# A change to a kernel

A Trainium2 kernel in raw Bass. Each change is traced through the code before it is run; then its result is given, and at the end why.

## The inputs

From the reference program:

~~~python
kernel_name = 'mk_perceiver_d2_seqx_r4_2e2080'
~~~

The reference program's inputs, by name, type and shape:

~~~text
x: float32 [1, 256, 512]
ctx_2048: float32 [1, 4096, 512]
L0_xattn_Wq: float32 [512, 512]
L0_xattn_Wk: float32 [512, 512]
L0_xattn_Wv: float32 [512, 512]
L0_attn_Wq: float32 [512, 512]
L0_attn_bq: float32 [512]
L0_attn_Bq: float32 [16, 512]
L0_attn_Aq: float32 [512, 16]
L0_attn_Wk: float32 [512, 512]
L0_attn_bk: float32 [512]
L0_attn_Bk: float32 [16, 512]
L0_attn_Ak: float32 [512, 16]
L0_attn_Wv: float32 [512, 512]
L0_attn_bv: float32 [512]
L0_attn_Bv: float32 [16, 512]
L0_attn_Av: float32 [512, 16]
L0_attn_Wo: float32 [512, 512]
L0_attn_bo: float32 [512]
L0_attn_Bo: float32 [16, 512]
L0_attn_Ao: float32 [512, 16]
L0_ffn_gate_w: float32 [16, 512]
L0_ffn_w_gate: float32 [16, 512, 352]
L0_ffn_w_up: float32 [16, 512, 352]
L0_ffn_w_down: float32 [16, 352, 512]
L0_ffn_ws_gate: float32 [512, 704]
L0_ffn_ws_up: float32 [512, 704]
L0_ffn_ws_down: float32 [704, 512]
L1_xattn_wq: float32 [512, 512]
L1_xattn_bq: float32 [512]
L1_xattn_wkv: float32 [1024, 512]
L1_xattn_bkv: float32 [1024]
L1_xattn_wp: float32 [512, 512]
L1_xattn_bp: float32 [512]
L1_attn_wq: float32 [512, 512]
L1_attn_wk: float32 [512, 128]
L1_attn_wv: float32 [512, 128]
L1_attn_wo: float32 [512, 512]
L1_ffn_wg: float32 [32, 512]
L1_ffn_w1: float32 [32, 512, 192]
L1_ffn_v1: float32 [32, 512, 192]
L1_ffn_w2: float32 [32, 192, 512]
~~~

## The kernel

This version passes the check below. Parts that the changes do not touch are left out, as marked.

~~~python
from contextlib import ExitStack
import concourse.bass as bass
import numpy as np
from concourse import mybir
F32 = mybir.dt.float32
F32R = mybir.dt.float32r
F16 = mybir.dt.float16
BF16 = mybir.dt.bfloat16
I32 = mybir.dt.int32
ALU = mybir.AluOpType
ACT = mybir.ActivationFunctionType
AX = mybir.AxisListType.X
P = 128
D = 512
NC = D // P
L = 256
NT = L // P
M = 4096
MT = M // P
# ... lines 20 to 23 left out
def stage_setup(nc, ctx, A):
# ... lines 25 to 27 left out
    g.xnT = ctx.enter_context(nc.sbuf_tensor("x_norm_T", [P, NC, L], F32))
    g.ident = ctx.enter_context(nc.sbuf_tensor("ident", [P, P], F32))
    g.ident16 = ctx.enter_context(nc.sbuf_tensor("ident16", [P, P], F16))
    g.ones = ctx.enter_context(nc.sbuf_tensor("ones", [P, P], F32))
    g.zeros = ctx.enter_context(nc.sbuf_tensor("zeros", [P, 512], BF16))
    g.neg_half = ctx.enter_context(nc.sbuf_tensor("neg_half", [P, 64], F32))
    g.psum = ctx.enter_context(nc.psum_tensor("psum", [P, 8, 512], F32))
    g.bank = [g.psum[:, i, :] for i in range(8)]
    g.norms = 0
    g.step, g.var_ready, g.rstd_ready, g.normed, g.turned = (
        ctx.enter_context(nc.semaphore("norm_" + n)) for n in ("step", "var_ready", "rstd_ready", "normed", "turned"))
    loaded = ctx.enter_context(nc.semaphore("x_loaded"))
    cleared = ctx.enter_context(nc.semaphore("ident_cleared"))
    made = ctx.enter_context(nc.semaphore("ident_made"))
    with nc.semaphore("first_of_stages") as first:
        g.stage_semaphores = range(first.num, 256)
    with nc.Block() as block:
        @block.sync
        def _(sp):
            sp.dma_start(g.x[:, :, :], A["x"]).then_inc(loaded, 16)
            sp.wait_ge(loaded, 16)
        @block.gpsimd
        def _(pool):
# ... lines 51 to 55 left out
            pool.affine_select(out=g.ident[:, :], in_=g.ident[:, :], compare_op=ALU.not_equal, fill=1.0,
                               base=0, pattern=[[-1, P]], channel_multiplier=1).then_inc(made, 1)
# ... lines 58 to 70 left out
            def _(sp):
                if i:
                    sp.sem_clear(g.stage_semaphores)
                prefetch(sp)
# ... lines 75 to 90 left out
            def _(pool):
                pool.wait_ge(g.var_ready, i + 1)
                pool.tensor_tensor(rstd[:, :], veps[:, :], g.neg_half[:, 0:NT], ALU.pow).then_inc(g.rstd_ready, 1)
            @block.tensor
            def _(pe):
                pe.wait_ge(g.normed, NT * (i + 1))
                for c in range(NC):
                    for t in range(NT):
                        last = pe.transpose(g.bank[c // 2][:, (c % 2) * L + t * P:(c % 2) * L + (t + 1) * P],
                                            g.xn[:, t, c * P:(c + 1) * P], g.ident[:, :])
                    if c % 2:
                        last.then_inc(g.turned, 1)
            @block.scalar
            def _(act):
                act.wait_ge(g.turned, 2 * i + 2)
                act.activation(g.xnT[:, 2:4, :].rearrange("p c n -> p (c n)"), g.bank[1][:, :], ACT.Copy)
# ... lines 107 to 110 left out
        def _(sp):
            sp.dma_start(out, g.x[:, :, :]).then_inc(stored, 16)
            sp.wait_ge(stored, 16)
XH = 32
XHD = D // XH
# ... lines 116 to 118 left out
class WeightSplit:
    def __init__(self, nc, ctx, tag, src, raw, hi, lo):
        self.src, self.raw, self.hi, self.lo = src, raw, hi, lo
        self.loaded = [ctx.enter_context(nc.semaphore(f"{tag}loaded{c}")) for c in range(NC)]
# ... lines 123 to 149 left out
def stage_cross0(nc, g, A):
    with ExitStack() as ctx:
        def sb(name, shape, dt):
            return ctx.enter_context(nc.sbuf_tensor("x0_" + name, shape, dt))
        def sem(name):
            return ctx.enter_context(nc.semaphore("x0_" + name))
        HH, HP, HG = XH // 2, XH // 4, XH // 8
        HW = HH * XHD
        STEPS = 2 * MT
        SLOTS = 4
# ... lines 160 to 166 left out
        wq = sb("wq", [P, NC, D], F32)
        wq_loaded = sem("wq_loaded")
# ... lines 169 to 200 left out
        probs = sb("probs", [P, HG, 4 * L], F32)
# ... lines 202 to 204 left out
        (q_projected, q_squared, q_step, q_stacked, q_turned, q_placed, w_rounded, w_split) = (
            sem(n) for n in ("q_projected", "q_squared", "q_step", "q_stacked", "q_turned", "q_placed",
                             "w_rounded", "w_split"))
# ... lines 208 to 215 left out
        acc, s_bank, kv_bank, turn_bank = g.bank[0:2], g.bank[2:6], g.bank[6], g.bank[7]
# ... lines 217 to 228 left out
        with nc.Block() as block:
            @block.sync
            def _(sp):
                with sp.Fori(0, MT // SLOTS - 1) as i:
                    for u in range(SLOTS):
                        sp.wait_ge(ctx_split, 4 * i + u + 1)
                        load_context(sp, u, 4 * i + u + SLOTS)
                with sp.Fori(0, MT // SLOTS) as i:
                    for u in range(SLOTS):
                        sp.wait_ge(ctx_split, 4 * i + u + MT - SLOTS + 1)
                        load_context(sp, u, 4 * i + u)
            @block.gpsimd
            def _(pool):
                pool.memset(vals[:, :, :, XHD:XHD + 1], 1.0).then_inc(consts_ready, 1)
            @block.tensor
            def _(pe):
                def project(s, c, out, at):
                    a = [b[:, s, c * P:(c + 1) * P] for b in (ctx_hi, ctx_lo)]
                    w = [b[:, c, at:at + HW] for b in (w_hi, w_lo)]
                    return product3(pe, out, a, w, c == 0, c == NC - 1)
# ... lines 249 to 266 left out
                def score(n, s, half, grp):
                    pe.wait_ge(probs_ready, 4 * n + grp + 1)
                    for b in range(2):
                        for a in range(2):
                            rows = slice(64 * a, 64 * a + 64)
# ... lines 272 to 275 left out
                def weigh(n, s, grp):
                    pe.wait_ge(probs_ready, 4 * n + grp + 1 + 2)
                    for q in range(4):
                        at = (q % 2) * 2 * L + (q // 2) * L
                        last = pe.matmul(acc[grp // 2][32 * q:32 * q + XHD + 1, (grp % 2) * L:(grp % 2 + 1) * L],
                                         vals[:, s % 2, 4 * grp + q, :], probs[:, grp, at:at + L],
                                         start=False, stop=False, skip_group_check=True)
                    last.then_inc(pv_done, 1)
# ... lines 284 to 397 left out
            def _(dve):
# ... lines 399 to 418 left out
                def stack(n, s):
                    scale = rs[:, (s % 2) * HH:(s % 2 + 1) * HH].unsqueeze(2).to_broadcast([P, HH, XHD])
# ... lines 421 to 449 left out
                for t in range(NT):
                    scale = q_rs[:, t * XH:(t + 1) * XH].unsqueeze(2).to_broadcast([P, XH, XHD])
# ... lines 452 to 490 left out
            def _(act):
                for b in range(2):
                    act.activation(oT[:, 4 + 2 * b:6 + 2 * b, :].rearrange("p a n -> p (a n)"), acc[b],
                                   ACT.Copy).then_inc(oT_ready, 1)
            @block.tensor
            def _(pe):
                for i in range(2):
                    for t in range(NT):
                        for grp in range(4 * i, 4 * i + 4):
                            if i and t == 0 and grp % 2 == 0:
                                pe.wait_ge(oT_ready, grp // 2 - 1)
                            last = pe.transpose(g.bank[4 + 2 * t + i][:, (grp % 4) * P:(grp % 4 + 1) * P],
                                                oT[:, grp, t * P:(t + 1) * P], g.ident[:, :])
                        last.then_inc(oT_turned, 1)
# ... lines 505 to 520 left out
def attention_core(nc, g, tag, pairs, scale, q_of, k_of, pv_of, mask, outT):
    LAG, TAKE_LAG, S_BANKS, SLOTS = 4, 2, 4, 5
    items = pairs * NT
    with ExitStack() as ctx:
        def sb(name, shape, dt):
            return ctx.enter_context(nc.sbuf_tensor(tag + name, shape, dt))
        def sem(name):
            return ctx.enter_context(nc.semaphore(tag + name))
        masked = sb("masked", [P, SLOTS, 2, L], F32) if mask is not None else None
        probs = sb("probs", [P, SLOTS, 2, L], F32)
        probsT = sb("probsT", [P, 2, NT, 2, L], F32)
        peak = sb("peak", [P, items, 2], F32)
        shift = sb("shift", [P, items, 2], F32)
        total = sb("total", [P, items, 2], F32)
        inverse = sb("inverse", [P, items, 2], F32)
        (scores_ready, masked_ready, peak_ready, shift_ready, exps_ready, inverse_ready, probs_a_ready, probs_b_ready, turned,
         probsT_ready, pv_done) = (sem(n) for n in ("scores_ready", "masked_ready", "peak_ready", "shift_ready",
                                                    "exps_ready", "inverse_ready", "probs_a_ready", "probs_b_ready", "turned",
                                                    "probsT_ready", "pv_done"))
        with nc.Block() as block:
            @block.tensor
            def _(pe):
# ... lines 543 to 553 left out
                def values(p):
                    pe.wait_ge(probsT_ready, NT * p + NT)
                    for v, a, kt, o, start in pv_of(p):
                        last = pe.matmul(o, v, probsT[:, p % 2, kt, a, :], start=start, stop=True,
                                         skip_group_check=True)
# ... lines 559 to 614 left out
            def _(pool):
                for i in range(items):
                    pool.wait_ge(inverse_ready, i + 1)
                    pool.tensor_scalar(probs[:, i % SLOTS, 0, :], probs[:, i % SLOTS, 0, :],
                                       inverse[:, i, 0:1], None, ALU.mult).then_inc(probs_a_ready, 1)
            @block.scalar
            def _(act):
                def exps(i):
# ... lines 623 to 625 left out
                    for a in range(2):
                        s = (masked[:, i % SLOTS, a, :] if mask is not None
                             else g.bank[i % S_BANKS][:, a * L:(a + 1) * L])
                        act.activation(probs[:, i % SLOTS, a, :], s, ACT.Exp, bias=shift[:, i, a:a + 1],
                                       scale=scale, accum_out=total[:, i, a:a + 1]).then_inc(exps_ready, 1)
                def take(i):
                    p, t = i // 2, i % 2
                    act.wait_ge(turned, i + 1)
                    if p >= 2:
                        act.wait_ge(pv_done, p - 1)
                    act.activation(probsT[:, p % 2, :, :, t * P:(t + 1) * P],
                                   g.bank[4 + t][:, :].rearrange("p (k a n) -> p k a n", k=NT, a=2),
                                   ACT.Copy).then_inc(probsT_ready, 1)
# ... lines 639 to 643 left out
                act.wait_ge(pv_done, pairs)
                act.activation(outT[:, 2:4, :].rearrange("p c n -> p (c n)"), g.bank[7][:, :], ACT.Copy)
A_H, A_HD, RANK, LORA = 16, 32, 16, 0.5
def stage_attn0(nc, g, A):
    with ExitStack() as ctx:
        def sb(name, shape, dt):
            return ctx.enter_context(nc.sbuf_tensor("a0_" + name, shape, dt))
        def sem(name):
            return ctx.enter_context(nc.semaphore("a0_" + name))
# ... lines 653 to 657 left out
        qT = sb("qT", [P, NC, L], F32)
        k_pad = sb("k_pad", [P, A_H, L], F32)
        v = sb("v", [P, NT, D], F32)
        outT = sb("outT", [P, NC, L], F32)
        w_loaded = [sem("w_loaded_" + n) for n in names]
        down_loaded, up_loaded, low_made, low_cleared, pad_cleared, q_done, k_done, v_done, lowo_made = (
            sem(n) for n in ("down_loaded", "up_loaded", "low_made", "low_cleared", "pad_cleared", "q_done",
                             "k_done", "v_done", "lowo_made"))
        def prefetch(sp):
            sp.dma_start(down[:, :, :, :], A["a0_down"]).then_inc(down_loaded, 16)
            sp.dma_start(up[:, :, :], A["a0_up"]).then_inc(up_loaded, 16)
            for n in (1, 0, 2, 3):
                sp.dma_start(w[n][:, :, :], A["a0_w" + names[n] + "T"]).then_inc(w_loaded[n], 16)
        stage_layernorm(nc, g, "ln_a0_", prefetch)
        with nc.Block() as block:
            @block.gpsimd
            def _(pool):
                pool.memset(low[:, :, :], 1.0).then_inc(low_cleared, 1)
                pool.memset(k_pad[:, :, :], 0.0).then_inc(pad_cleared, 1)
            @block.tensor
            def _(pe):
# ... lines 679 to 686 left out
                for n in (1, 0):
# ... lines 688 to 693 left out
                    last.then_inc((q_done, k_done)[n], 1)
# ... lines 695 to 701 left out
                last.then_inc(v_done, 1)
            @block.vector
            def _(dve):
                dve.wait_ge(low_cleared, 1)
                dve.wait_ge(low_made, 1)
                for n in range(3):
                    dve.tensor_scalar(low[0:RANK, n, :], g.bank[n][0:RANK, 0:L], LORA, None,
                                      ALU.mult).then_inc(lowo_made, 1)
                dve.wait_ge(pad_cleared, 1)
                dve.wait_ge(k_done, 1)
# ... lines 712 to 717 left out
            def _(act):
                act.wait_ge(q_done, 1)
                for b in range(2):
                    act.activation(qT[:, 2 * b:2 * b + 2, :].rearrange("p c n -> p (c n)"), g.bank[4 + b][:, :],
                                   ACT.Copy)
                act.wait_ge(v_done, 1)
                for t in range(NT):
                    act.activation(v[:, t, :], g.bank[t][:, :], ACT.Copy)
        def pv_of(p):
            for kt in range(NT):
                for a in range(2):
                    h = 2 * p + a
                    m, j = h // 4, h % 4
                    yield (v[:, kt, h * A_HD:(h + 1) * A_HD], a, kt,
                           g.bank[6 + m // 2][32 * j:32 * j + 32, (m % 2) * L:(m % 2 + 1) * L], kt == 0)
        attention_core(nc, g, "a0c_", A_H // 2, A_HD ** -0.5,
                       lambda p, t: qT[:, p // 2, t * P:(t + 1) * P],
                       lambda p: k_pad[:, 2 * p:2 * p + 2, :].rearrange("p a n -> p (a n)"), pv_of, None, outT)
        low2, low2_made, out_done = sem("low2"), sem("low2_made"), sem("out_done")
        with nc.Block() as block:
            @block.tensor
            def _(pe):
                for c in range(NC):
                    last = pe.matmul(g.bank[0][0:RANK, 0:L], down[:, c, 3, :], outT[:, c, :],
                                     start=(c == 0), stop=(c == NC - 1))
                last.then_inc(low2, 1)
                pe.wait_ge(w_loaded[3], 16)
                for t in range(NT):
                    for c in range(NC):
                        pe.matmul(g.bank[2 + t][:, :], outT[:, c, t * P:(t + 1) * P], w[3][:, c, :],
                                  start=(c == 0), stop=False)
                    pe.wait_ge(low2_made, 1)
                    pe.matmul(g.bank[2 + t][:, :], low[:, 3, t * P:(t + 1) * P], up[:, 3, :],
                              start=False, stop=True).then_inc(out_done, 1)
            @block.vector
            def _(dve):
                dve.wait_ge(low2, 1)
                dve.tensor_scalar(low[0:RANK, 3, :], g.bank[0][0:RANK, 0:L], LORA, None,
                                  ALU.mult).then_inc(low2_made, 1)
                for t in range(NT):
                    dve.wait_ge(out_done, t + 1)
                    dve.tensor_tensor(g.x[:, t, :], g.x[:, t, :], g.bank[2 + t][:, :], ALU.add)
B_H, B_HD, B_KV = 32, 16, 8
def stage_attn1(nc, g, A):
    with ExitStack() as ctx:
        def sb(name, shape, dt):
# ... lines 764 to 863 stand in the diff
def round_to_grid(dve, tiles, grid, per_grid, done, count):
    T = range(len(tiles))
    def col(a, i):
        return a[:, i:i + 1]
    for step, run in enumerate((
            lambda i: dve.tensor_reduce(col(grid, i), tiles[i], AX, ALU.max, apply_absolute_value=True),
            lambda i: dve.tensor_scalar(col(grid, i), col(grid, i), 1.0 / QMAX, 1e-8, ALU.mult, ALU.max),
            lambda i: dve.reciprocal(col(per_grid, i), col(grid, i)),
            lambda i: dve.tensor_scalar(tiles[i], tiles[i], col(per_grid, i), ROUND, ALU.mult, ALU.add),
            lambda i: dve.tensor_scalar(tiles[i], tiles[i], ROUND + QMAX, ROUND - QMAX, ALU.min, ALU.max),
            lambda i: dve.tensor_scalar(tiles[i], tiles[i], ROUND, col(grid, i), ALU.subtract, ALU.mult))):
        for i in T:
            if step:
                dve.wait_ge(done, count + len(tiles) * (step - 1) + i + 1)
            run(i).then_inc(done, 1)
    count += 6 * len(tiles)
    dve.wait_ge(done, count)
    return count
def stage_cross1(nc, g, A):
    with ExitStack() as ctx:
        def sb(name, shape, dt, c=ctx):
            return c.enter_context(nc.sbuf_tensor("x1_" + name, shape, dt))
        def sem(name):
            return ctx.enter_context(nc.semaphore("x1_" + name))
        keys_dram = nc.dram_tensor("x1_keys_dram", (MT // 2, 2, P, NC, 2 * P), F32, kind="Internal").ap()
        wpT = sb("wpT", [P, NC, D], F32)
        q_stack = sb("q_stack", [P, Y_H, L], F32R)
        bias = sb("bias", [P, 2, NC], F32)
        vals = sb("vals", [P, MT, D], F32)
        peaks = sb("peaks", [P, NT, Y_H, MT // 4], F32)
        pass_scope = ExitStack()
        qT_hi = sb("qT_hi", [P, NC, L], F32R, pass_scope)
        qT_lo = sb("qT_lo", [P, NC, L], F32R, pass_scope)
        stack_stored = sem("stack_stored")
        ctx_raw = sb("ctx_raw", [P, 2, NC, 2 * P], F32, pass_scope)
        ctx_loaded = [sem("ctx_loaded0"), sem("ctx_loaded1")]
        w_hi = sb("w_hi", [P, NC, 2 * D], F32R, pass_scope)
        w_lo = sb("w_lo", [P, NC, 2 * D], F32R, pass_scope)
        with ExitStack() as c1:
            wq = sb("wq", [P, NC, D], F32, c1)
# ... lines 904 to 906 left out
            qT = sb("qT", [P, NC, L], F32, c1)
            per_grid = sb("per_grid", [P, 16], F32, c1)
            grid = sb("grid", [P, 16], F32, c1)
            (wq_loaded, wp_loaded, bias_loaded, grid_step, x_rounded, wq_rounded,
             wp_rounded, x_turned, w_turned, w_copied, x_copied, q_done, q_ready, split) = (sem(n) for n in (
# ... lines 912 to 916 left out
            def prefetch(sp):
                sp.dma_start(wq[:, :, :], A["x1_wq"]).then_inc(wq_loaded, 16)
                sp.dma_start(wp[:, :, :], A["x1_wp"]).then_inc(wp_loaded, 16)
                sp.dma_start(bias[:, :, :], A["x1_bias"]).then_inc(bias_loaded, 16)
                kv.load(sp)
                for s in range(2):
                    sp.dma_start(ctx_raw[:, s, :, :], A["ctxT2"][s]).then_inc(ctx_loaded[s], 16)
            stage_layernorm(nc, g, "ln_x1_", prefetch)
            with nc.Block() as block:
                @block.gpsimd
                def _(pool):
                    for c in range(NC):
                        kv.rest(pool, c)
                @block.vector
                def _(dve):
# ... lines 932 to 934 left out
                    dve.wait_ge(wq_loaded, 16)
# ... lines 936 to 943 left out
                    dve.wait_ge(q_done, 1)
                    for m in range(NC):
                        dve.tensor_scalar(qT[:, m, :], g.bank[2 + m // 2][:, (m % 2) * L:(m % 2 + 1) * L],
                                          bias[:, 0, m:m + 1], Y_HD ** -0.5, ALU.add, ALU.mult).then_inc(q_ready, 1)
                    dve.wait_ge(q_ready, NC)
                    dve.tensor_copy(qT_hi[:, :, :], qT[:, :, :]).then_inc(split, 1)
# ... lines 950 to 953 left out
                def _(pe):
# ... lines 955 to 976 left out
                    last.then_inc(q_done, 1)
                    turn(wp, wp_rounded)
                @block.scalar
                def _(act):
                    for b in range(2):
                        act.wait_ge(x_turned, b + 1)
                        act.activation(xqT[:, 2 * b:2 * b + 2, :].rearrange("p c n -> p (c n)"), g.bank[b][:, :],
                                       ACT.Copy).then_inc(x_copied, 1)
                    for c in range(NC):
                        kv.round(act, c)
                    for i, dst in enumerate((wqT, wpT)):
                        for c in range(NC):
                            act.wait_ge(w_turned, NC * i + c + 1)
                            act.activation(dst[:, c, :], g.bank[4 + c][:, :], ACT.Copy).then_inc(w_copied, 1)
        with ExitStack() as c2:
# ... lines 992 to 995 left out
            hi_stored = [sem("hi_stored0"), sem("hi_stored1")]
            lo_stored = [sem("lo_stored0"), sem("lo_stored1")]
            keys_lo_ready = sem("keys_lo_ready")
            ctx_hi_ready, ctx_split, unit_done, unit_taken, keys_hi_ready, scores_ready, scores_read = (
                sem(n) for n in ("ctx_hi_ready", "ctx_split", "unit_done", "unit_taken", "keys_hi_ready",
# ... lines 1001 to 1012 left out
            with nc.Block() as block:
# ... lines 1014 to 1057 left out
                def _(pe):
# ... lines 1059 to 1077 left out
                    def score(k, u, i, banks, read):
                        m, t = i // NT, i % NT
                        pe.wait_ge(scores_read, NC * NT * k + read + 1)
                        for j in range(BANKS):
                            rows = slice(32 * j, 32 * j + 32)
                            last = pe.matmul(banks[j], qT_hi[rows, m, t * P:(t + 1) * P], keys_hi[rows, u, m, :],
                                             start=True, stop=True)
                        last.then_inc(scores_ready, 1)
# ... lines 1086 to 1168 left out
        def load_keys(sp, n, s, cs=slice(0, NC), loaded=None):
# ... lines 1170 to 1174 left out
        with nc.sbuf_tensor("x1_peak", [P, NT, Y_H], F32) as peak, nc.sbuf_tensor("x1_peakT", [Y_H, L], F32R) as peakT:
            peak_found, peak_turned, peak_taken, peak_placed = (
                sem(n) for n in ("peak_found", "peak_turned", "peak_taken", "peak_placed"))
            with nc.Block() as block:
                @block.vector
                def _(dve):
                    dve.tensor_reduce(peak[:, :, :], peaks[:, :, :, :], AX, ALU.max).then_inc(peak_found, 1)
                    dve.wait_ge(peak_turned, 1)
                    dve.tensor_scalar(peakT[:, :], g.bank[0][0:Y_H, 0:L], -1.0, None, ALU.mult).then_inc(peak_taken, 1)
                @block.tensor
                def _(pe):
                    for b in g.bank[4:8]:
                        pe.matmul(b[:, :], g.zeros[:, 0:P], g.zeros[:, :], start=True, stop=False,
                                  skip_group_check=True)
                    pe.wait_ge(peak_found, 1)
                    for t in range(NT):
                        last = pe.transpose(g.bank[0][0:Y_H, t * P:(t + 1) * P], peak[:, t, :], g.ident[:, :])
                    last.then_inc(peak_turned, 1)
                @block.gpsimd
                def _(pool):
                    pool.memset(k_stack[3 * Y_HD:3 * Y_HD + 1, 0, :, :].bitcast(F32), 1.0)
                @block.scalar
                def _(act):
                    act.activation(k_stack[3 * Y_HD:3 * Y_HD + 1, 1, :, :].rearrange("p h (a n) -> p (h a) n", n=P),
                                   g.ones[3 * Y_HD:3 * Y_HD + 1, :].unsqueeze(1).to_broadcast([1, 2 * Y_H, P]),
                                   ACT.Copy)
                @block.sync
                def _(sp):
                    load_keys(sp, 0, 0, slice(0, NC // 2), k_first)
                    sp.wait_ge(peak_taken, 1)
                    sp.dma_start(q_stack[3 * Y_HD:3 * Y_HD + 1, :, :].bitcast(F32), peakT[:, :].bitcast(F32)).then_inc(peak_placed, 16)
                    load_keys(sp, 0, 0, slice(NC // 2, NC))
                    load_keys(sp, 1, 1)
                    sp.wait_ge(peak_placed, 16)
        with ExitStack() as c4:
            RING, LAG, BANKS = Y_PAIRS, 4, 4
            probs = sb("probs", [P, RING, 2 * L], F32, c4)
            warm = sb("warm", [P, 1], F32, c4)
            s_ready, probs_ready, pv_done, added = (
# ... lines 1214 to 1222 left out
            with nc.Block() as block:
                @block.sync
                def _(sp):
                    with sp.Fori(0, MT // 4 - 1) as i:
                        for s in range(2):
                            sp.wait_ge(s_ready, 16 * (2 * i + s) + 16)
                            load_keys(sp, 2 * i + s + 2, s)
# ... lines 1230 to 1265 left out
                def _(pe):
                    def add_up(p, src):
                        for a in range(2):
                            h = 2 * p + a
                            grp, q = h // 4, (h % 4 + 2) % 4
                            last = pe.matmul(g.bank[6 + grp // 2][32 * q:32 * q + 32, (grp % 2) * L:(grp % 2 + 1) * L],
                                             g.ones[:, 0:32], src[:, p, a * L:(a + 1) * L], start=False, stop=False,
                                             skip_group_check=True)
# ... lines 1274 to 1332 left out
                def _(sp):
                    sp.dma_start(bv[:, :], A["x1_bv"]).then_inc(bv_loaded, 16)
                    sp.dma_start(bp[:, :], A["x1_bp"]).then_inc(bp_loaded, 16)
# ... lines 1336 to 1392 left out
def stage_moe(nc, g, A, tag, experts, best, hidden, shared, normalise):
    total = experts + shared
    widths = [min(P, hidden - f) for f in range(0, hidden, P)]
    FC = len(widths)
    FULL = sum(w == P for w in widths)
    PACKED = widths[-1] <= P // 2
    rows = [slice(0, w) for w in widths]
# ... lines 1400 to 1402 left out
    with ExitStack() as ctx:
        def sb(name, shape, dt, c=ctx):
            return c.enter_context(nc.sbuf_tensor(tag + name, shape, dt))
        def sem(name):
            return ctx.enter_context(nc.semaphore(tag + name))
# ... lines 1408 to 1457 left out
        with nc.Block() as block:
            @block.sync
            def _(sp):
                with sp.Fori(0, total // 2 - 1) as i:
                    for u in range(2):
                        sp.wait_ge(gu_split, NC * (2 * i + u) + NC)
                        load_up(sp, 2 * i + u + 2, u)
                        sp.wait_ge(w_split, 2 * i + u + 1)
                        load_down(sp, 2 * i + u + 2, u)
# ... lines 1467 to 1529 left out
            def _(dve):
# ... lines 1531 to 1574 left out
                def add(e, u, t):
# ... lines 1576 to 1648 left out
def stage_moe1(nc, g, A):
    tag, E, BEST, H = "m1_", 32, 8, 192
    PAIRS, FC, REST = E // 2, 3, H - P
    with ExitStack() as ctx:
        def sb(name, shape, dt):
            return ctx.enter_context(nc.sbuf_tensor(tag + name, shape, dt))
        def sem(name):
            return ctx.enter_context(nc.semaphore(tag + name))
# ... lines 1657 to 1715 left out
        with nc.Block() as block:
# ... lines 1717 to 1747 left out
            def _(act):
# ... lines 1749 to 1754 left out
                def activate(k, j):
                    for f in range(2):
                        count = 4 * k + 2 * j + f + 1
                        src = gu_bank[2 * j][:, 0:L] if f == 0 else gu_bank[2 * j + 1][gate_rows[j], 0:L]
# ... lines 1759 to 1793 left out
            def _(dve):
# ... lines 1795 to 1798 left out
                def find_maximum():
# ... lines 1800 to 1803 left out
                    dve.tensor_scalar(stat[:, :, 0:1], top[:, :, 0:1], -1.0, None, ALU.mult).then_inc(shift_ready, 1)
                    return n
                def route_tokens(n):
                    dve.wait_ge(exps_ready, NT)
                    n = after(dve.reciprocal(stat[:, :, 2:3], stat[:, :, 1:2]), n)
                    for t in range(NT):
# ... lines 1810 to 1818 left out
                        dve.tensor_scalar(r, r, stat[:, t, 3:4], None, ALU.mult).then_inc(route_ready, 1)
# ... lines 1820 to 1827 left out
                def hide(k, j):
                    for f in range(2):
# ... lines 1830 to 1832 left out
                        dve.tensor_tensor(h[r, c, :], silu[r, c, :], ups, ALU.mult).then_inc(h_ready, 1)
                def weigh(k, u):
                    dve.wait_ge(h_ready, 4 * k + 8)
                    dve.wait_ge(weight_loaded[u], 64 * (k // 2 + 1) if isinstance(k, int) else 32 * k + 64 - 32 * u)
                    dve.tensor_tensor(hw[:, :, :], h[:, :, :],
                                      weight[:, u, :, :], ALU.mult).then_inc(scaled, 1)
# ... lines 1839 to 1869 left out
                for t in range(NT):
                    dve.wait_ge(y_done, PAIRS + 2)
# ... lines 1872 to 1907 left out
                last.then_inc(route_turned, 1)
                def body(k, u, at):
                    if at + 1 < PAIRS:
                        for j in range(2):
                            up(k + 1, 1 - u, j)
                    down(k, u)
                turns(pe, body)
STAGES = {"x0": stage_cross0, "a0": stage_attn0, "m0": stage_moe0,
          "x1": stage_cross1, "a1": stage_attn1, "m1": stage_moe1}
def perceiver(nc, A, out, stages=tuple(STAGES)):
    with ExitStack() as ctx:
        g = stage_setup(nc, ctx, A)
        for name in stages:
            STAGES[name](nc, g, A)
        stage_finish(nc, ctx, g, out)
def chunked(w):
    return np.ascontiguousarray(w.reshape(-1, P, w.shape[-1]).transpose(1, 0, 2))
def lay_out(inputs):
    a = {k: np.asarray(v) for k, v in inputs.items()}
    ctx_rows = a["ctx_2048"][0]
    out = {
        "x": np.ascontiguousarray(a["x"][0].reshape(NT, P, D).transpose(1, 0, 2)),
        "ctxT": np.ascontiguousarray(ctx_rows.reshape(MT, P, NC, P).transpose(0, 3, 2, 1).reshape(MT, P, D)),
        "x0_wqT": chunked(a["L0_xattn_Wq"].T),
    }
    kv = np.concatenate([a["L0_xattn_Wk"], a["L0_xattn_Wv"]], axis=0)
    wk, wv = kv[0::2], kv[1::2]
    out["x0_wkvT"] = chunked(np.concatenate([w[D // 2 * half:D // 2 * (half + 1)] for half in range(2)
                                             for w in (wk, wv)], axis=0).T)
    out["a0_down"] = np.ascontiguousarray(np.stack([chunked(a[f"L0_attn_B{n}"].T) for n in "qkvo"], axis=2))
    out["a0_up"] = np.ascontiguousarray(np.stack(
# ... lines 1939 to 1950 stand in the diff
    out["x1_wkvT"] = chunked(a["L1_xattn_wkv"].T)
    out["x1_bias"] = np.ascontiguousarray(
        np.stack([a["L1_xattn_bq"], a["L1_xattn_bkv"][:D]]).reshape(2, NC, P).transpose(2, 0, 1))
    out["x1_bv"] = np.ascontiguousarray(np.broadcast_to(a["L1_xattn_bkv"][None, D:], (P, D)))
    out["x1_bp"] = np.ascontiguousarray(a["L1_xattn_bp"][None])
    def experts(tag, gate, wg, wu, wd):
        out[tag + "gate"] = chunked(gate.T)
        gu = np.concatenate([wg, wu], axis=2)
        rest = wg.shape[2] % P
        if rest <= P // 2:
            gu = np.concatenate([w[:, :, f:f + P] for f in range(0, wg.shape[2], P) for w in (wg, wu)], axis=2)
        out[tag + "gu"] = np.ascontiguousarray(gu.reshape(gu.shape[0], NC, P, -1).transpose(0, 2, 1, 3))
        out[tag + "down"] = np.ascontiguousarray(wd)
    def halves(w, axis):
        return np.stack(np.split(w, 2, axis=axis))
    experts("m0_", a["L0_ffn_gate_w"],
            np.concatenate([a["L0_ffn_w_gate"], halves(a["L0_ffn_ws_gate"], 1)]),
            np.concatenate([a["L0_ffn_w_up"], halves(a["L0_ffn_ws_up"], 1)]),
            np.concatenate([a["L0_ffn_w_down"], halves(a["L0_ffn_ws_down"], 0)]))
    out["m1_gate"] = chunked(a["L1_ffn_wg"].T)
    wg, wu, wd = a["L1_ffn_w1"], a["L1_ffn_v1"], a["L1_ffn_w2"]
    rest = np.stack([wu[:, :, P:], wg[:, :, P:]], axis=2)
    rest[1::2] = rest[1::2, :, ::-1]
    gu = np.concatenate([wg[:, :, :P], wu[:, :, :P], rest.reshape(rest.shape[0], D, -1)], axis=2)
    out["m1_gu"] = np.ascontiguousarray(gu.reshape(gu.shape[0], NC, P, -1).transpose(0, 2, 1, 3))
    out["m1_down"] = np.ascontiguousarray(np.stack(
        [wd[0::2, :P], wd[1::2, :P], np.concatenate([wd[0::2, P:], wd[1::2, P:]], axis=1)], axis=2))
    return out
def kernel(**inputs):
    import concourse.bacc as bacc
    from concourse.bass_utils import run_bass_kernel_spmd
    arrays = {f"in_{name}": array for name, array in lay_out(inputs).items()}
    nc = bacc.Bacc("TRN2", target_bir_lowering=False, num_devices=1)
    A = {name[3:]: nc.dram_tensor(name, array.shape, mybir.dt.from_np(array.dtype), kind="ExternalInput").ap()
# ... lines 1985 to 1989 left out
~~~

## The check

Each version is built for the chip and then run in the instruction-level simulator with its race detector on. The run must end, and the outputs must be finite and agree with the reference within bounds. A version can fail by a data race, a semaphore race, a deadlock, NaN or inf, wrong values, a read of memory that it has not written, or a refusal by the build. The simulator fills memory that was never written with NaN and refuses most reads of bytes that still belong to an earlier tile. The race detector takes semaphore waits and drains, with what follows from them, as order. Queue order serves between TensorE's matmuls and transposes, except in the row-tile case below; on another engine it does not order a compute instruction's write after an earlier compute instruction's read, whatever the distance. It also counts as data races, when nothing orders them, two engines on one PSUM bank and 32-partition quadrant, reads included; two matmuls from different row tiles of one tiling mode into one bank and quadrant; and two Pool instructions in which different Q7 cores both read or both write the same 16 partitions, the cores being counted from each operand's start partition. A wait on an engine's compute instruction covers its earlier compute instructions. Most reads of SBUF or PSUM bytes last written under another tensor's name are refused, padding included.

## Change 1, to the kernel above

~~~diff
--- before.py
+++ after.py
@@ -764,100 +764,212 @@
             return ctx.enter_context(nc.sbuf_tensor("a1_" + name, shape, dt))
         def sem(name):
             return ctx.enter_context(nc.semaphore("a1_" + name))
+        J, PAIRS, SEEN = B_H // B_KV, B_KV // 2, L + P
         wq = sb("wq", [P, NC, D], F32)
-        wk = sb("wk", [P, NC, D], F32)
+        wk = sb("wk", [P, NC, B_KV * B_HD], F32)
         wv = sb("wv", [P, NC, B_KV * B_HD], F32)
         wo = sb("wo", [P, NC, D], F32)
-        rows = sb("rows", [P, 8], F32)
-        mask = sb("mask", [P, NT, L], F32)
-        qT = sb("qT", [P, NC, L], F32)
-        k_pad = sb("k_pad", [P, B_H, L], F32)
-        v = sb("v", [P, NT, B_KV, 3, B_HD], F32)
-        outT = sb("outT", [P, NC, L], F32)
-        wq_loaded, wk_loaded, wv_loaded, wo_loaded, rows_loaded, v_cleared, mask_cleared, q_done, k_done, v_done = (
-            sem(n) for n in ("wq_loaded", "wk_loaded", "wv_loaded", "wo_loaded", "rows_loaded", "v_cleared",
-                             "mask_cleared", "q_done", "k_done", "v_done"))
+        kT = sb("kT", [P, L], F32)
+        q_pad = sb("q_pad", [P, B_KV, L], F32)
+        k_pad = sb("k_pad", [P, B_KV, L], F32)
+        v_pad = sb("v_pad", [P, NT, B_KV, 2 * B_HD], F32)
+        ones_pad = sb("ones_pad", [P, 2, 2 * B_HD], F32)
+        mask = sb("mask", [P, 2, P], F32)
+        mask16 = sb("mask16", [P, 2, 2, P], BF16)
+        ident16 = sb("ident_bf16", [P, P], BF16)
+        peak = sb("peak", [P, NT, B_H], F32)
+        peakT = sb("peakT", [B_H, L], F32)
+        probs = sb("probs", [P, 2, J, SEEN], F32)
+        inverse = sb("inverse", [P, 2, L], F32)
+        outT = sb("outT", [P, PAIRS, L], F32)
+        (wq_loaded, wk_loaded, wv_loaded, wo_loaded, k_cleared, mask_cleared, mask_cut, mask_made, v_cleared,
+         k_done, k_taken, k_placed, q_done, q_taken, q_placed, v_done, v_taken, tops_ready, tops_read, peak_turned,
+         peak_taken, peak_placed, scores_ready, probs_ready, pv_done, inverted, divided, out_done) = (
+             sem(n) for n in (
+                 "wq_loaded", "wk_loaded", "wv_loaded", "wo_loaded", "k_cleared", "mask_cleared", "mask_cut",
+                 "mask_made", "v_cleared", "k_done", "k_taken", "k_placed", "q_done", "q_taken", "q_placed",
+                 "v_done", "v_taken", "tops_ready", "tops_read", "peak_turned", "peak_taken", "peak_placed",
+                 "scores_ready", "probs_ready", "pv_done", "inverted", "divided", "out_done"))
+        ORDER = list(range(0, B_KV, 2)) + list(range(1, B_KV, 2))
+        acc, total = g.bank[4:6], g.bank[6:8]
         def prefetch(sp):
-            for dst, name, s in ((wk, "a1_wk", wk_loaded), (wq, "a1_wq", wq_loaded), (wv, "a1_wv", wv_loaded),
-                                 (wo, "a1_wo", wo_loaded)):
-                sp.dma_start(dst[:, :, :], A[name]).then_inc(s, 16)
-            sp.dma_start(rows[:, :], A["rows16"]).then_inc(rows_loaded, 16)
+            sp.dma_start(wk[:, :, :], A["a1_wk"]).then_inc(wk_loaded, 16)
+            sp.dma_start(wq[:, :, :], A["a1_wq"]).then_inc(wq_loaded, 16)
+            sp.dma_start(wv[:, :, :], A["a1_wv"]).then_inc(wv_loaded, 16)
         stage_layernorm(nc, g, "ln_a1_", prefetch)
         with nc.Block() as block:
+            @block.sync
+            def _(sp):
+                sp.wait_ge(k_cleared, 1)
+                sp.wait_ge(k_taken, 1)
+                for j in range(J):
+                    sp.dma_start(k_pad[32 * j:32 * j + B_HD, :, :],
+                                 kT[:, :].rearrange("(n d) k -> d n k", d=B_HD)).then_inc(k_placed, 16)
+                sp.wait_ge(q_taken, 2)
+                for j in range(J):
+                    sp.dma_start(q_pad[32 * j:32 * j + B_HD, 1::2, :],
+                                 q_pad[32 * j + B_HD:32 * j + 2 * B_HD, 0::2, :]).then_inc(q_placed, 16)
+                sp.dma_start(wo[:, :, :], A["a1_wo"]).then_inc(wo_loaded, 16)
+                sp.wait_ge(q_placed, 16 * J)
+                sp.wait_ge(peak_taken, 1)
+                for j in range(J):
+                    sp.dma_start(q_pad[32 * j + B_HD:32 * j + B_HD + 1, :, :],
+                                 peakT[B_KV * j:B_KV * j + B_KV, :]).then_inc(peak_placed, 16)
             @block.gpsimd
             def _(pool):
-                pool.memset(v[:, :, :, :, :].rearrange("p t h s d -> p (t h s d)"), 0.0).then_inc(v_cleared, 1)
-                pool.memset(mask[:, :, :].rearrange("p t n -> p (t n)"), 0.0).then_inc(mask_cleared, 1)
+                pool.memset(k_pad[:, :, :], 1.0).then_inc(k_cleared, 1)
+                pool.memset(mask[:, :, :], 0.0).then_inc(mask_cleared, 1)
+                pool.tensor_copy(ident16[:, :], g.ident[:, :])
                 pool.wait_ge(mask_cleared, 1)
-                for t in range(NT):
-                    pool.affine_select(out=mask[:, t, :], in_=mask[:, t, :], compare_op=ALU.is_ge, fill=-1e10,
-                                       base=-P * t, pattern=[[1, L]], channel_multiplier=-1)
+                pool.affine_select(out=mask[:, 0, :], in_=mask[:, 0, :], compare_op=ALU.is_ge, fill=-1e10,
+                                   base=0, pattern=[[1, P]], channel_multiplier=-1).then_inc(mask_cut, 1)
+                pool.affine_select(out=mask[:, 1, :], in_=mask[:, 1, :], compare_op=ALU.is_ge, fill=-1e10,
+                                   base=0, pattern=[[-1, P]], channel_multiplier=1).then_inc(mask_cut, 1)
+                pool.wait_ge(mask_cut, 2)
+                pool.tensor_copy(mask16[:, :, 0, :], mask[:, :, :])
+                pool.tensor_copy(mask16[:, :, 1, :], mask[:, :, :]).then_inc(mask_made, 1)
+                pool.memset(v_pad[:, :, :, :], 0.0)
+                pool.memset(ones_pad[:, :, :], 0.0).then_inc(v_cleared, 1)
+                pool.wait_ge(v_cleared, 1)
+                for a in range(2):
+                    last = pool.memset(ones_pad[:, a, a * B_HD:(a + 1) * B_HD], 1.0)
+                last.then_inc(v_cleared, 1)
             @block.tensor
             def _(pe):
-                for n, w, loaded, done in ((1, wk, wk_loaded, k_done), (0, wq, wq_loaded, q_done)):
-                    pe.wait_ge(loaded, 16)
-                    for m in range(NC):
-                        o = g.bank[4 + 2 * n + m // 2][:, (m % 2) * L:(m % 2 + 1) * L]
-                        for c in range(NC):
-                            last = pe.matmul(o, w[:, c, m * P:(m + 1) * P], g.xnT[:, c, :], start=(c == 0),
-                                             stop=(c == NC - 1))
-                    last.then_inc(done, 1)
+                def tops(i):
+                    n = ORDER[i]
+                    pe.wait_ge(tops_read, i - 1) if i >= 2 else None
+                    banks = g.bank[4 * (i % 2):4 * (i % 2) + 4]
+                    for t in range(NT):
+                        for j in range(J):
+                            pe.matmul(banks[j][:, t * L:t * L + L - t * P],
+                                      q_pad[32 * j:32 * j + B_HD, n, t * P:(t + 1) * P],
+                                      k_pad[32 * j:32 * j + B_HD, n, t * P:L], start=True, stop=False,
+                                      skip_group_check=True)
+                    for j in range(J):
+                        last = pe.matmul(banks[j].rearrange("p (t k) -> p t k", t=NT)[:, :, 0:P], ident16[:, :],
+                                         mask16[:, 0, :, :], start=False, stop=True, skip_group_check=True)
+                    last.then_inc(tops_ready, 1)
+                def score(n):
+                    if n:
+                        pe.wait_ge(probs_ready, n)
+                    for kt, at in ((1, 0), (0, L)):
+                        for j in range(J):
+                            rows = slice(32 * j, 32 * j + B_HD + 1)
+                            wide = P * (kt + 1)
+                            pe.matmul(g.bank[j][:, at:at + wide], k_pad[rows, n, kt * P:(kt + 1) * P],
+                                      q_pad[rows, n, 0:wide], start=True, stop=False, skip_group_check=True)
+                    for j in range(J):
+                        last = pe.matmul(g.bank[j][:, P:SEEN], ident16[:, :],
+                                         mask16[:, 1, :, :].rearrange("p a k -> p (a k)"), start=False, stop=True,
+                                         skip_group_check=True)
+                    last.then_inc(scores_ready, 1)
+                def weigh(n):
+                    pe.wait_ge(probs_ready, n + 1)
+                    p, a = n // 2, n % 2
+                    for b, w in ((acc[p // 2], None), (total[p // 2], ones_pad[:, a, :])):
+                        for kt, at in ((1, 0), (0, L)):
+                            wide = P * (kt + 1)
+                            for j in range(J):
+                                last = pe.matmul(b[32 * j:32 * j + 32, (p % 2) * L:(p % 2) * L + wide],
+                                                 v_pad[:, kt, n, :] if w is None else w,
+                                                 probs[:, n % 2, j, at:at + wide], start=False, stop=False,
+                                                 skip_group_check=True)
+                    last.then_inc(pv_done, 1)
+                def project(c):
+                    pe.wait_ge(divided, c + 1)
+                    for t in range(NT):
+                        last = pe.matmul(g.bank[t][:, :], outT[:, c, t * P:(t + 1) * P], wo[:, c, :],
+                                         start=(c == 0), stop=(c == NC - 1))
+                        if c == NC - 1:
+                            last.then_inc(out_done, 1)
+                pe.wait_ge(wk_loaded, 16)
+                for c in range(NC):
+                    last = pe.matmul(g.bank[0][:, 0:L], wk[:, c, :], g.xnT[:, c, :], start=(c == 0),
+                                     stop=(c == NC - 1))
+                last.then_inc(k_done, 1)
+                pe.wait_ge(wq_loaded, 16)
+                for m in range(NC):
+                    for c in range(NC):
+                        last = pe.matmul(g.bank[6 + m // 2][:, (m % 2) * L:(m % 2 + 1) * L],
+                                         wq[:, c, m * P:(m + 1) * P], g.xnT[:, c, :], start=(c == 0),
+                                         stop=(c == NC - 1))
+                    if m % 2:
+                        last.then_inc(q_done, 1)
+                pe.wait_ge(mask_made, 1)
+                pe.wait_ge(k_placed, 16 * J)
+                pe.wait_ge(q_taken, 2)
+                for i in range(B_KV):
+                    if i == B_KV // 2:
+                        pe.wait_ge(q_placed, 16 * J)
+                    tops(i)
                 pe.wait_ge(wv_loaded, 16)
+                pe.wait_ge(tops_read, B_KV - 1)
                 for t in range(NT):
                     for c in range(NC):
                         last = pe.matmul(g.bank[t][:, 0:P], g.xnT[:, c, t * P:(t + 1) * P], wv[:, c, :],
                                          start=(c == 0), stop=(c == NC - 1))
                 last.then_inc(v_done, 1)
+                pe.wait_ge(tops_read, B_KV)
+                for t in range(NT):
+                    last = pe.transpose(g.bank[2][0:B_H, t * P:(t + 1) * P], peak[:, t, :], g.ident[:, :])
+                last.then_inc(peak_turned, 1)
+                for b in acc + total:
+                    pe.matmul(b, g.zeros[:, 0:P], g.zeros[:, :], start=True, stop=False, skip_group_check=True)
+                pe.wait_ge(v_cleared, 2)
+                pe.wait_ge(v_taken, 1)
+                pe.wait_ge(peak_placed, 16 * J)
+                score(0)
+                for n in range(B_KV):
+                    if n + 1 < B_KV:
+                        score(n + 1)
+                    weigh(n)
+                pe.wait_ge(wo_loaded, 16)
+                for c in range(PAIRS):
+                    project(c)
             @block.vector
             def _(dve):
-                dve.wait_ge(rows_loaded, 16)
                 dve.wait_ge(k_done, 1)
-                for h in range(0, B_H // 2):
-                    m, j = h // 8, h % 8
-                    dve.tensor_scalar(k_pad[:, h, :], g.bank[6 + m // 2][:, (m % 2) * L:(m % 2 + 1) * L],
-                                      rows[:, j:j + 1], None, ALU.mult)
+                dve.tensor_copy(kT[:, :], g.bank[0][:, 0:L]).then_inc(k_taken, 1)
+                for i in range(B_KV):
+                    n, at = ORDER[i], 4 * (i % 2)
+                    dve.wait_ge(tops_ready, i + 1)
+                    for t in range(NT):
+                        last = dve.tensor_reduce(
+                            peak[:, t, :].rearrange("p (j n) -> p j n", n=B_KV)[:, :, n:n + 1]
+                            .rearrange("p j n -> p (j n)"),
+                            g.psum[:, at:at + 4, t * L:t * L + L - t * P], AX, ALU.max)
+                    last.then_inc(tops_read, 1)
+                dve.wait_ge(peak_turned, 1)
+                dve.tensor_scalar(peakT[:, :], g.bank[2][0:B_H, 0:L], -1.0, None, ALU.mult).then_inc(peak_taken, 1)
+                for p in range(PAIRS):
+                    at = slice((p % 2) * L, (p % 2 + 1) * L)
+                    dve.wait_ge(pv_done, 2 * p + 2)
+                    dve.reciprocal(inverse[:, p % 2, :], total[p // 2][:, at]).then_inc(inverted, 1)
+                    dve.wait_ge(inverted, p + 1)
+                    dve.tensor_tensor(outT[:, p, :], acc[p // 2][:, at], inverse[:, p % 2, :],
+                                      ALU.mult).then_inc(divided, 1)
+                for t in range(NT):
+                    dve.wait_ge(out_done, t + 1)
+                    dve.tensor_tensor(g.x[:, t, :], g.x[:, t, :], g.bank[t][:, :], ALU.add)
             @block.scalar
             def _(act):
-                act.wait_ge(rows_loaded, 16)
-                act.wait_ge(k_done, 1)
-                for h in range(B_H // 2, B_H):
-                    m, j = h // 8, h % 8
-                    act.activation(k_pad[:, h, :], g.bank[6 + m // 2][:, (m % 2) * L:(m % 2 + 1) * L],
-                                   ACT.Copy, scale=rows[:, j:j + 1])
-                act.wait_ge(q_done, 1)
                 for b in range(2):
-                    act.activation(qT[:, 2 * b:2 * b + 2, :].rearrange("p c n -> p (c n)"), g.bank[4 + b][:, :],
-                                   ACT.Copy, scale=B_HD ** -0.5)
-                act.wait_ge(v_cleared, 1)
+                    act.wait_ge(q_done, b + 1)
+                    act.activation(q_pad[:, 4 * b:4 * b + 4:2, :], g.bank[6 + b].rearrange("p (m q) -> p m q", m=2),
+                                   ACT.Copy, scale=B_HD ** -0.5).then_inc(q_taken, 1)
+                act.wait_ge(v_cleared, 2)
                 act.wait_ge(v_done, 1)
                 for t in range(NT):
-                    act.activation(v[:, t, :, 1, :], g.bank[t][:, 0:P].rearrange("p (h d) -> p h d", d=B_HD),
-                                   ACT.Copy)
-        def pv_of(p):
-            m, j = p // 4, p % 4
-            o = g.bank[6 + m // 2][32 * j:32 * j + 32, (m % 2) * L:(m % 2 + 1) * L]
-            for a in range(2):
-                for kt in range(NT):
-                    w = v[:, kt, p // 2, :, :].rearrange("p s d -> p (s d)")[:, (1 - a) * B_HD:(3 - a) * B_HD]
-                    yield w, a, kt, o, a == 0 and kt == 0
-        attention_core(nc, g, "a1c_", B_H // 2, 1.0,
-                       lambda p, t: qT[:, p // 4, t * P:(t + 1) * P],
-                       lambda p: k_pad[:, 2 * p:2 * p + 2, :].rearrange("p a n -> p (a n)"), pv_of, mask, outT)
-        out_done = sem("out_done")
-        with nc.Block() as block:
-            @block.tensor
-            def _(pe):
-                pe.wait_ge(wo_loaded, 16)
-                for t in range(NT):
-                    for c in range(NC):
-                        last = pe.matmul(g.bank[2 + t][:, :], outT[:, c, t * P:(t + 1) * P], wo[:, c, :],
-                                         start=(c == 0), stop=(c == NC - 1))
-                    last.then_inc(out_done, 1)
-            @block.vector
-            def _(dve):
-                for t in range(NT):
-                    dve.wait_ge(out_done, t + 1)
-                    dve.tensor_tensor(g.x[:, t, :], g.x[:, t, :], g.bank[2 + t][:, :], ALU.add)
+                    src = g.bank[t][:, 0:P].rearrange("p (n d) -> p n d", d=B_HD)
+                    for a in range(2):
+                        last = act.activation(v_pad[:, t, a::2, a * B_HD:(a + 1) * B_HD], src[:, a::2, :], ACT.Copy)
+                last.then_inc(v_taken, 1)
+                for n in range(B_KV):
+                    act.wait_ge(scores_ready, n + 1)
+                    if n >= 2:
+                        act.wait_ge(pv_done, n - 1)
+                    act.activation(probs[:, n % 2, :, :], g.psum[:, 0:4, 0:SEEN], ACT.Exp).then_inc(probs_ready, 1)
 Y_H, Y_HD = 16, 32
 Y_PAIRS = Y_H // 2
 QMAX = 127.0
@@ -1939,12 +2051,12 @@
         [np.concatenate([a[f"L0_attn_A{n}"].T, a[f"L0_attn_b{n}"][None]], axis=0) for n in "qkvo"], axis=1))
     for n in "qkvo":
         out[f"a0_w{n}T"] = chunked(a[f"L0_attn_W{n}"].T)
-    out["a1_wq"] = chunked(a["L1_attn_wq"])
-    wk = a["L1_attn_wk"].reshape(D, B_KV, 1, B_HD)
-    out["a1_wk"] = chunked(np.broadcast_to(wk, (D, B_KV, B_H // B_KV, B_HD)).reshape(D, D))
+    heads = [B_H // B_KV * (2 * m + a) + j for m in range(B_KV // 2) for j in range(B_H // B_KV) for a in range(2)]
+    order = np.concatenate([np.arange(B_HD * h, B_HD * (h + 1)) for h in heads])
+    out["a1_wq"] = chunked(a["L1_attn_wq"][:, order])
+    out["a1_wk"] = chunked(a["L1_attn_wk"])
     out["a1_wv"] = chunked(a["L1_attn_wv"])
-    out["a1_wo"] = chunked(a["L1_attn_wo"])
-    out["rows16"] = np.ascontiguousarray(np.repeat(np.eye(8, dtype=np.float32), B_HD, axis=0))
+    out["a1_wo"] = chunked(a["L1_attn_wo"][order])
     out["ctxT2"] = np.ascontiguousarray(ctx_rows.reshape(MT // 2, 2 * P, NC, P).transpose(0, 3, 2, 1))
     out["x1_wq"] = chunked(a["L1_xattn_wq"])
     out["x1_wp"] = chunked(a["L1_xattn_wp"])
~~~

### Trace

1. The hunks in order.
 - The tensor hunk gives `wk` 128 columns. It drops `rows`, `qT` and `v`, and adds `kT`, `q_pad`, an 8-slot `k_pad`, `v_pad`, `ones_pad`, two masks, `ident16`, `peak`, `peakT`, `probs` and `inverse`.
 - The semaphore hunk replaces ten semaphores by 28, and sets `acc` to banks 4-5 and `total` to banks 6-7.
 - `prefetch` drops `wo` and `rows`.
 - The sync block is new: k placement, q placement, the `wo` load and the peak rows.
 - Pool builds masks, padding and ones.
 - PE gains `tops`, `score`, `weigh` and `project`; `attention_core` is no longer called here.
 - DVE gains `kT`, the peaks, the division and the residual add. ACT gains `q_pad`, `v_pad` and `Exp`.
 - `lay_out` permutes wq columns and wo rows by `heads`, and leaves wk unbroadcast.

2. Is the head layout consistent? `heads` runs m, then j, then a, so column 128m+32j+16a+d is head 4(2m+a)+j. ACT writes `q_pad[:, 4 * b:4 * b + 4:2, :]`, which is slots 0,2 and then 4,6, so slot 2m holds chunk m. The DMA moves rows 32j+16..32j+31 of slot 2m to rows 32j..32j+15 of slot 2m+1. KV head n=2m+a thus lies in slot n for every j. `v_pad` puts head n at columns 16a, so the output row is 32j+16a+d in chunk p=m, and `a1_wo` uses the same `order`. The layout agrees.

3. Do the peak rows fit? `peak` column is 8j+n, and the transpose gives `peakT` row 8j+n. Rows 8j..8j+7 go to `q_pad[32j+16, 0:8, :]`. `k_pad` row 32j+16 keeps 1.0, since the k placement writes 16 rows only. The overwritten q row was the source of the q placement, and `sp.wait_ge(q_placed, 16 * J)` stands before. That closes it.

4. Is the k placement source legal? `kT[:, :].rearrange("(n d) k -> d n k", d=B_HD)` has dim 0 stepping one partition and n stepping 16 partitions. The Trainium skill, DMA: Bandwidth & Descriptors, says an SBUF-side DMA pattern whose later dim steps whole partitions builds and runs but is mis-addressed inside the partition of dim 0. For n=1 the step is 16*256 fp32 = 16384 bytes past the start of a 1 KiB tensor, hence into another tensor's bytes. On the chip k heads 1..7 are wrong. Whether the simulator takes the flat reading or the chip's is not shown by any printed line. This stays a possible G or F.

5. PSUM reuse in the early part. K uses bank 0 and DVE reads it; `tops(0)` follows `k_placed`, which follows `k_taken`. Q uses banks 6-7, and `pe.wait_ge(q_taken, 2)` precedes the tops. `tops(2)` waits `tops_read` 1, and `tops(7)` waits 6, the read of i=5 on banks 4-7. V goes to banks 0-1 after `tops_read` 7, the read of i=6. The transpose into bank 2 and the zeroing of banks 4-7 follow `tops_read` 8. `score(0)` writes banks 0-3 after `v_taken` and `peak_placed`, the latter following DVE's read of bank 2. All ordered.

6. Row tiles: `tops` and `score` use row tile j into bank j only, so no two row tiles of one mode meet in a bank. The mask matmul uses all 128 rows, another mode.

7. Written bits in `score`: kt=1 writes columns 0..255 with `start=True`, then kt=0 writes 256..383 of the same bank with `start=True`. The skill's PSUM page says such a matmul clears the bits of the whole 2 KiB bank over the written quadrants. The mask matmul with `start=False` covers columns 128..383. Columns 256..383 have their bits set and add. Columns 128..255 have clear bits, so the mask overwrites the scores of keys 128..255 against queries 128..255. Those entries become 0 or -1e10, Exp gives 1 or 0, and half of the queries get a uniform average. That is a finite fault, F. In `tops` the same thing hits columns 0..127 of t=0, and there it alters the shift.

8. Main loop counts. PE runs score(0), score(1), weigh(0), score(2), weigh(1), score(3), weigh(2), and so on to weigh(7). `score(n)` waits `probs_ready` n; `weigh(n)` waits n+1. ACT n=2 waits `scores_ready` 3 and `pv_done` 1. The last ACT trip, n=7, waits `pv_done` 6, which weigh(5) gives before weigh(6). No cycle is found, and the probs slot n%2 is freed by weigh(n-2).

9. Does DVE's division have its banks to itself? For p=0 DVE waits `pv_done` 2, given by weigh(1), and reads `total[0]` (bank 6) and `acc[0]` (bank 4), columns 0..255, all partitions. Weigh(2) has p=1, and `acc[p // 2]`, `total[p // 2]` are again banks 4 and 6, columns 256..511, in all four quadrants. What holds weigh(2) back? Its only wait is `pe.wait_ge(probs_ready, n + 1)` = 3. Score(3) before it also waits `probs_ready` 3. ACT's third Exp waits `scores_ready` 3 and `pv_done` 1, with no wait on DVE. PE first waits on `divided` in `project(0)`, after weigh(7). So `dve.reciprocal(inverse[:, 0, :], total[0]...)` and the multiply from bank 4 have no order against the matmuls of weigh(2) and weigh(3).

10. Do disjoint columns rescue this? The check counts two engines on one bank and quadrant, and the skill's PSUM page says a different address in the same bank and quadrant still collides. Middle trip: p=1 waits `pv_done` 4, while weigh(4) moves to banks 5 and 7, which is separate. For p=2 DVE waits 6 and reads banks 5 and 7, while weigh(6) and weigh(7) write them: the same conflict. Last trip: p=3 waits 8, after which PE writes banks 0-1 only.

11. Remaining places. `project` writes banks 0-1 after `probs_ready` 8, so Exp has finished reading them; DVE adds after `out_done`. `inverse` slot reuse at p=2 overwrites what the p=0 multiply read; `inverted` p+1 waits cover only reciprocals directly, but `pv_done` gives no order with that multiply. PE waits on `divided` only later, so this write after an earlier DVE read is also unordered by the stated rule. Pool's `mask16` and `ones_pad` writes are fenced by `mask_cut` and `v_cleared`.

12. Weighing. The unordered bank 4 and 6 accesses of DVE against weigh(2) follow from the printed waits on every schedule, and the race detector counts them. The k placement comes earlier, but its effect in the simulator is uncertain. The overwritten scores would show only in the final comparison. The forecast is a data race by PSUM bank conflict.

Verdict before the run: it fails with a data race (chance of passing: 4 in 100).

### Result

The version was refused by the build.

~~~text
AssertionError: Cannot rearrange SBTensorHandle or PSumTensorHandle across different partitions
  line 2099, in kernel: perceiver(nc, A, out)
  line 2033, in perceiver: STAGES[name](nc, g, A)
  line 801, in stage_attn1: @block.sync
  line 807, in _: kT[:, :].rearrange("(n d) k -> d n k", d=B_HD)).then_inc(k_placed, 16)
~~~

## Trying a fix

Step 4 found line 807: the rearrange of `kT` puts n, which steps 16 partitions, behind d; the build refuses that. Plain 16-row slices, one per j and n, supply the placement in 32 DMAs, so `k_placed` reaches 512. The patch also mends steps 7, 9 and 11.

~~~diff
--- before.py
+++ after.py
@@ -804,6 +804,7 @@
                 sp.wait_ge(k_taken, 1)
                 for j in range(J):
-                    sp.dma_start(k_pad[32 * j:32 * j + B_HD, :, :],
-                                 kT[:, :].rearrange("(n d) k -> d n k", d=B_HD)).then_inc(k_placed, 16)
+                    for n in range(B_KV):
+                        sp.dma_start(k_pad[32 * j:32 * j + B_HD, n, :],
+                                     kT[B_HD * n:B_HD * (n + 1), :]).then_inc(k_placed, 16)
                 sp.wait_ge(q_taken, 2)
                 for j in range(J):
@@ -845,5 +846,5 @@
                             pe.matmul(banks[j][:, t * L:t * L + L - t * P],
                                       q_pad[32 * j:32 * j + B_HD, n, t * P:(t + 1) * P],
-                                      k_pad[32 * j:32 * j + B_HD, n, t * P:L], start=True, stop=False,
+                                      k_pad[32 * j:32 * j + B_HD, n, t * P:L], start=(t == 0), stop=False,
                                       skip_group_check=True)
                     for j in range(J):
@@ -859,5 +860,5 @@
                             wide = P * (kt + 1)
                             pe.matmul(g.bank[j][:, at:at + wide], k_pad[rows, n, kt * P:(kt + 1) * P],
-                                      q_pad[rows, n, 0:wide], start=True, stop=False, skip_group_check=True)
+                                      q_pad[rows, n, 0:wide], start=(kt == 1), stop=False, skip_group_check=True)
                     for j in range(J):
                         last = pe.matmul(g.bank[j][:, P:SEEN], ident16[:, :],
@@ -868,4 +869,6 @@
                     pe.wait_ge(probs_ready, n + 1)
                     p, a = n // 2, n % 2
+                    if n % 4 == 2:
+                        pe.wait_ge(divided, p)
                     for b, w in ((acc[p // 2], None), (total[p // 2], ones_pad[:, a, :])):
                         for kt, at in ((1, 0), (0, L)):
@@ -898,5 +901,5 @@
                         last.then_inc(q_done, 1)
                 pe.wait_ge(mask_made, 1)
-                pe.wait_ge(k_placed, 16 * J)
+                pe.wait_ge(k_placed, 16 * J * B_KV)
                 pe.wait_ge(q_taken, 2)
                 for i in range(B_KV):
~~~

The slices keep partitions in dim 0, so the refusal goes. One `start` per bank lets the second product overwrite and the mask add. Weigh(2) and weigh(6) wait for `divided` 1 and 3, both due from earlier `pv_done` counts, so no cycle arises; through `pv_done` this also orders the reuse of `inverse`. The risk is another build refusal in code never reached, such as the `peak` view, or a race in left-out code. A pass is more likely than not. Chance of passing: 72 in 100.

The patched version passed the check.

The pass confirms that plain slices build and that the 512 count is met. It cures the refusal; the patched version was not run on a chip. The `start` flags and the `divided` wait were not tested alone, so neither is proven. That wait holds weigh(2) and weigh(6) until the division has finished with their banks. The try is wrong that step 11 needed mending: the wait for `inverted` 2 already covers the p=0 multiply, ahead of the p=2 write.

## Why change 1 failed

The deciding rule comes from the message: the builder will not rearrange an SBUF or PSUM tensor across different partitions, as this view does by splitting the partition axis over two dims. The message gives no reason, but the refusal fits the rule that step 4 cites: on the SBUF side of a DMA only dim 0 may step partitions. No schedule or semaphore matters. Before the change no such view was needed: DVE and ACT wrote `k_pad` straight from the banks, masked by `rows`, on the same partitions.

On a chip. The build refuses this version, so no program exists and nothing reaches a chip.

The trace in hindsight. Step 4 had the right expression but left "a possible G or F". It assumed that the expression would build, and never weighed a refusal for a call that splits the partition axis of an SBUF tensor. Its sentence that k heads 1..7 are wrong on the chip is therefore false for this version, which is never built. Step 12 then ranked a simulator fault above one met while building.

Step 11 is false about `inverse`. At p=1, `dve.wait_ge(inverted, p + 1)` waits for a reciprocal issued after the p=0 multiply, and a wait on an engine's compute instruction covers its earlier compute instructions. So the p=2 write is ordered.

The bank conflict of steps 9 and 10 and the cleared written bits of step 7 follow from the printed lines. No run met either: the first version was not built, and the patched version mends both along with the refusal.

To carry over. When a change adds a `rearrange` to an SBUF or PSUM tensor, check whether it splits or moves the partition axis, and weigh a build refusal before any race. Plain partition slices, one DMA per block and a wait for their full count, are a form that builds here.
